# A change to a kernel

A Trainium2 kernel in Tile. Each change is traced through the code before it is run; then its result is given, and at the end why.

## The inputs

From the reference program:

~~~python
kernel_name = 'mk_adj_resnorm_d4_adj_64_5ce835'
~~~

The reference program's inputs, by name, type and shape:

~~~text
x: float32 [3327, 64]
adj: float32 [3327, 3327]
L0_gnn_t: float32 [1]
L1_gnn_att_W: float32 [128, 1]
L1_gnn_att_b: float32 [1]
L2_gnn_W: float32 [2, 128, 64]
L3_gnn_weight: float32 [64, 64]
L3_gnn_bias: float32 [64]
~~~

## The kernel

This version passes the check below. Parts that the changes do not touch are left out, as marked.

~~~python
from contextlib import ExitStack
import numpy as np
import concourse.bass as bass
import concourse.tile as tile
from concourse import mybir
from concourse.masks import make_identity
from concourse._compat import with_exitstack
F32 = mybir.dt.float32
BF16 = mybir.dt.bfloat16
I16 = mybir.dt.int16
I32 = mybir.dt.int32
AF = mybir.ActivationFunctionType
ALU = mybir.AluOpType
AX = mybir.AxisListType
PSUM = bass.MemoryType.PSUM
P = 128
N = 3327
NB = 26
NP = NB * P
D = 64
CW = 416
HALF = NP // 2
NBH = NB // 2
def slot(jb):
    return 2 * (jb % NBH) + jb // NBH
CPH = HALF // CW
QW = NP // 4
CPQ = QW // CW
EARLY = 4
LATE = 2
UNDER_WAY = 4
LN_EPS = 1e-5
MIN_NORM = 1e-15
ATANH_MAX = float(np.float32(1.0 - 1e-7))
# ... lines 35 to 38 left out
MIN_VAR = 1e-6
LOG_NORM = float(np.arctanh(np.float64(ATANH_MAX)))
CUBIC_LEAD = -0.4082944518361063
CUBIC_ROOT = -1.39229596292
CUBIC_SHIFT = 0.0453813261445
CUBIC_REST = 1.75705840270866
NEIGH = 100
GROUP = 3
# ... lines 47 to 52 stand in the diff
    tc: tile.TileContext,
    x_in: bass.AP,
    adjT: bass.AP,
    att_w: bass.AP,
    att_b: bass.AP,
    w2: bass.AP,
    w3: bass.AP,
    b3: bass.AP,
    out: bass.AP,
):
    nc = tc.nc
    const = ctx.enter_context(tc.tile_pool(name="const", bufs=1))
    small = ctx.enter_context(tc.tile_pool(name="small", bufs=2))
    xpool = ctx.enter_context(tc.tile_pool(name="xpool", bufs=2))
    early = ctx.enter_context(tc.tile_pool(name="early", bufs=1))
    dram = ctx.enter_context(tc.tile_pool(name="dram", bufs=1, space=bass.MemoryType.DRAM))
    x0 = xpool.tile([P, NB, D], F32, tag="x", name="x0")
    for h, queue in enumerate((nc.sync, nc.scalar)):
        queue.dma_start(
            x0[:, h::2, :], x_in[h * HALF : (h + 1) * HALF].rearrange("(c p) d -> p c d", p=P)
        )
    ident = const.tile([P, P], F32, name="ident")
    make_identity(nc, ident)
    lj = const.tile([P, NB, D], F32, name="lj")
    in_order = ExitStack()
    in_order.enter_context(
        tc.manual_schedule(
            engines={
                mybir.EngineType.PE, mybir.EngineType.Activation, mybir.EngineType.DVE,
                mybir.EngineType.Pool, mybir.EngineType.SP,
# ... lines 83 to 85 left out
    ones = const.tile([P, 1], F32, name="ones")
    nc.vector.memset(ones, 1.0)
    attw_dg = const.tile([P, 4], F32, name="attw_dg")
    nc.vector.memset(attw_dg, 0.0)
    attb_sb = const.tile([P, 1], F32, name="attb_sb")
# ... lines 91 to 96 left out
    nc.sync.dma_start(attb_sb, att_b.partition_broadcast(P))
    warm = const.tile([P, 1], F32, name="warm_r")
    nc.scalar.activation(warm, ones, AF.Sqrt)
    kept = {}
    for jb in range(NB - 1, NB - EARLY - 1, -1):
        kept[jb] = early.tile([P, NP], F32, name=f"kept_{jb}")
    def keep(blocks):
        for jb in blocks:
# ... lines 105 to 111 stand in the diff
    nc.gpsimd.memset(b3_sb, 0.0)
    attw_sb = const.tile([D, 2], F32, name="attw_sb")
    with nc.allow_non_contiguous_dma(reason="two short columns"):
        for h in range(2):
            rows = slice(h * D, (h + 1) * D)
            nc.sync.dma_start(
                w2_dg[rows, :, rows], w2.rearrange("k (t p) d -> p (k t) d", p=D)
            )
            nc.sync.dma_start(w3_dg[rows, rows], w3)
        nc.sync.dma_start(b3_sb[:D, :], b3.rearrange("(d o) -> d o", o=1))
        nc.sync.dma_start(attw_sb, att_w.rearrange("(t d) o -> d (t o)", d=D))
    real = const.tile([P, NB], F32, name="real")
# ... lines 124 to 127 left out
    )
    tri_f = const.tile([P, P], F32, name="tri_f")
    nc.gpsimd.memset(tri_f, -STEP)
    nc.gpsimd.affine_select(
        out=tri_f, in_=tri_f, compare_op=ALU.is_gt, fill=0.0, base=0,
        pattern=[[-1, P]], channel_multiplier=1,
    )
    nc.gpsimd.affine_select(
# ... lines 136 to 142 stand in the diff
        nc.vector.memset(center[rows, rows], -1.0 / D)
    nc.vector.tensor_tensor(center, center, ident, ALU.add)
    center_4 = center.unsqueeze(1).to_broadcast([P, 4, P])
    center2 = const.tile([P, D], F32, name="center2")
    nc.vector.tensor_tensor(center2, center[:, :D], center[:, D:], ALU.add)
    all_m = const.tile([P, P + 2], F32, name="all_m")
    nc.vector.tensor_copy(all_m[:, :P], ident)
    nc.vector.tensor_copy(all_m[:, P:], ident[:, D - 1 :: D])
    for h in range(2):
        rows, last = slice(h * D, (h + 1) * D), slice((h + 1) * D - 1, (h + 1) * D)
        nc.vector.tensor_scalar(all_m[rows, last], ident[rows, last], -1.0, None, ALU.add)
    but_last = const.tile([P, 2], F32, name="but_last")
# ... lines 155 to 157 left out
    tri = const.tile([P, P], BF16, name="tri")
    rest = const.tile([P, P], BF16, name="rest")
    def block(pool, jb, **kw):
        at = pool.tile([P, NP], F32, **kw)
        nc.sync.dma_start(at, adjT[jb * P : (jb + 1) * P, :])
        return at
    fours = [(g, min(4, NBH - g)) for g in range(0, NBH, 4)]
    threes = [(g, min(3, NBH - g)) for g in range(0, NBH, 3)]
    def bc(v, width=D):
        return v.unsqueeze(2).to_broadcast([P, NB, width])
    def stat(tag):
        return small.tile([P, NB], F32, tag=tag, name=tag)
    def dot(nat, a, b, tag):
        prod = nat.tile([P, NB, D], F32, tag="prod", name=f"prod_{tag}")
        if a is b:
            nc.scalar.activation(prod, a, AF.Square)
# ... lines 174 to 176 left out
        nc.vector.tensor_reduce(r, prod, axis=AX.X, op=ALU.add)
# ... lines 178 to 189 left out
    def layernorm(nat, h, xn):
        mean = stat("ln_mean")
        nc.vector.tensor_reduce(mean, h, axis=AX.X, op=ALU.add)
        nc.vector.tensor_scalar(mean, mean, 1.0 / D, None, ALU.mult)
        nc.vector.tensor_tensor(h, h, bc(mean), ALU.subtract)
        var = dot(nat, h, h, "ln_var")
        nc.vector.tensor_scalar(var, var, 1.0 / D, LN_EPS, ALU.mult, ALU.add)
        nc.vector.tensor_tensor(xn, h, bc(rsqrt(var, "ln")), ALU.mult)
    def to_columns(ps, src, width, dst, name):
        for g in range(0, NB, 4):
            n = min(4, NB - g)
            pt = ps.tile([P, 4 * P], F32, tag="pt", name=f"pt_{name}_{g}")
            for c in range(n):
                nc.tensor.transpose(pt[:width, c * P : (c + 1) * P], src[:, slot(g + c), :], ident)
            copy = nc.vector.tensor_copy if (g // 4) % 2 else nc.scalar.copy
            copy(dst[:width, g * P : (g + n) * P], pt[:width, : n * P])
    def by_half(v):
        return v.rearrange("p (n h) d -> p n h d", h=2)
    def stack_columns(ps, src, dst, name):
        pairs = by_half(src)
        for g in range(0, NBH, 4):
            n = min(4, NBH - g)
            pt = ps.tile([P, 4 * P], F32, tag="pt", name=f"pt_{name}_{g}")
            for c in range(n):
                nc.tensor.transpose(
                    pt[:, c * P : (c + 1) * P],
                    pairs[:, g + c].rearrange("p h d -> p (h d)"),
                    ident,
                )
            copy = nc.vector.tensor_copy if (g // 4) % 2 else nc.scalar.copy
            copy(dst[:, g * P : (g + n) * P], pt[:, : n * P])
    def to_rows(ps, src, width, name):
        per = 512 // width
        for g, n in ((0, 7), (7, 6), (13, 7), (20, 6)):
            pt = ps.tile([P, per, width], F32, tag="pr", name=f"pr_{name}_{g}")
            for c in range(n):
                nc.tensor.transpose(
                    pt[:, c, :], src[:width, (g + c) * P : (g + c + 1) * P], ident[:width, :width]
                )
            yield g, n, pt[:, :n, :]
    def layer_3_constants():
        nc.gpsimd.tensor_copy(tri, tri_f)
# ... lines 232 to 238 stand in the diff
        l3m = None
        in_order = ctx.enter_context(ExitStack())
        in_order.enter_context(tc.manual_schedule(engines={mybir.EngineType.PE}))
        steps = [(h, jb) for h in range(2) for jb in range(NB - 1, -1, -1)]
        mask, ws = {}, {}
        def masks(q):
            nonlocal l3m
            if l3m is None:
                more_ctx.close()
                l3m = ctx.enter_context(
                    tc.tile_pool(name="l3m", bufs=AHEAD + 3, reuse_waits="tile")
                )
            if q >= len(steps):
                return
            h, jb = steps[q]
            half = slice(h * HALF, (h + 1) * HALF)
            if jb in kept:
                at = kept[jb][:, half]
            else:
                at = l3w.tile([P, HALF], F32, tag="ah", bufs=4, name=f"ah_{h}_{jb}")
                nc.sync.dma_start(at, adjT[jb * P : (jb + 1) * P, half])
            mask[q] = l3m.tile([P, HALF], BF16, tag="mask", name=f"mask_{h}_{jb}")
            nc.vector.tensor_scalar(mask[q], at, 0.0, None, ALU.not_equal)
        groups = fours
        def to_stack(ps, src, dst, g, n, copy, name):
            pt = ps.tile([P, 4 * P], F32, tag="pt", name=f"pt_{name}_{g}")
            for c in range(n):
                nc.tensor.transpose(
                    pt[:, c * P : (c + 1) * P],
                    by_half(src)[:, g + c].rearrange("p h d -> p (h d)"), ident,
                )
            copy(dst[:, g * P : (g + n) * P], pt[:, : n * P])
        def node_products(ps, hT, w, g, n, name):
            pt = ps.tile([P, 4, 2, D], F32, tag="pn", name=f"pn_{name}_{g}")
            for c in range(n):
                nc.tensor.matmul(
                    pt[:, c].rearrange("p h d -> p (h d)"),
# ... lines 276 to 294 stand in the diff
                groups = fours if k else threes
                def top(i, copy=nc.vector.tensor_copy):
                    g, n = groups[i]
                    pn = node_products(l2p, hT, w2_dg[:, 2 * k, :], g, n, f"l2_{k}")
                    copy(by_half(hw)[:, g : g + n], pn)
                def bottom(c):
                    nc.tensor.matmul(
                        acc[c], w2_dg[:, 2 * k + 1, :], hT[:, c * CW : (c + 1) * CW],
                        start=c not in begun, stop=False, skip_group_check=True,
                    )
                    begun.add(c)
                def add(c, jb, last=False):
                    for h in range(2):
                        o = h * HALF + c * CW
                        nc.tensor.matmul(
                            acc[c][h * D : (h + 1) * D, :], hw[:, slot(jb), :],
                            blocks[jb][:, o : o + CW], start=c not in begun, stop=last,
                            skip_group_check=True,
# ... lines 313 to 322 stand in the diff
                    turned(0)
                    turned(1)
                    top(0, nc.scalar.copy)
                    turned(2)
                    top(1)
                    for c in range(CPH):
                        add(c, order[0])
                    turned(3)
                    top(2)
                    turned(4)
                    top(3)
                    for c in range(CPH):
                        add(c, order[1])
# ... lines 336 to 341 stand in the diff
                else:
                    top(0)
                    bottom(0)
                    bottom(1)
                    top(1)
                    bottom(2)
                    for c in range(CPH - 1):
                        add(c, order[0])
                    top(2)
                    bottom(CPH - 1)
                    add(CPH - 1, order[0])
# ... lines 353 to 355 left out
                for i, jb in enumerate(order):
                    if jb not in blocks:
                        if len(seen) % (UNDER_WAY + 2) < 2 and (k == 0 or len(seen) < 2):
                            blocks[jb] = held[jb] = block(more, jb, tag="bt", name=f"bt_l2_{k}_{jb}")
                        else:
                            blocks[jb] = block(strm, jb, tag="at", name=f"at_l2_{k}_{jb}")
                        seen[jb] = blocks[jb]
                    for c in range(CPH):
                        add(c, jb)
# ... lines 365 to 374 stand in the diff
        def count(c, mat, q, start):
            for e in range(2):
                of = slice((2 * c + e) * CW, (2 * c + e + 1) * CW)
                nc.tensor.matmul(
# ... lines 379 to 397 stand in the diff
            first = steps[q + 1][1] == NB - 1
            if not first:
                count(c, rest, q, False)
            count(c, tri, q + 1, first)
        def rsqrt_of(v, w):
            nc.vector.tensor_scalar(v, v, 1.0 / D, LN_EPS, ALU.mult, ALU.add)
            return rsqrt(v, "ln", w)
        def spread(v, n):
            return v.unsqueeze(2).to_broadcast([P, n, D])
        ahead_ctx.close()
        kept = {jb: at for jb, at in kept.items() if jb >= NB - EARLY}
        l3n = ctx.enter_context(tc.tile_pool(name="l3n", bufs=1, reuse_waits="tile"))
# ... lines 410 to 492 stand in the diff
        acc, later = {}, []
        def acc_tile(name):
            return l3a.tile([P, 2, 512], F32, tag="acc", name=name)
        def products(q, c):
            h, jb = steps[q]
            first, last = jb == NB - 1, jb == 0
            if first:
                acc[h, c] = acc_tile(f"acc3_{h}_{c}")[:, :, :CW]
            def high(q, c):
                for e in range(2):
                    nc.tensor.matmul(
                        acc[h, c][:, e, :], s12[:, slot(jb)].rearrange("p t d -> p (t d)"),
                        ws[q, c][:, e, :], start=first, stop=last,
                    )
            later.append((q, c))
            if not last:
                high(q, c)
            if c and (len(later) == 2 * GROUP or last):
                for ql, cl in later:
                    for e in range(2):
                        nc.tensor.matmul(
                            acc[h, cl][e * D : (e + 1) * D, e, :], s3[:, slot(steps[ql][1]), :],
                            ws[ql, cl][:, e, :], start=False, stop=False,
                        )
                later.clear()
                if last:
                    high(q, 0)
                    high(q, 1)
        def sums_out(h):
            accT = cols.tile([P, HALF], F32, tag="hT", name=f"accT_{h}")
            to = [
                accT[:, 2 * c * CW : 2 * (c + 1) * CW].rearrange("p (e k) -> p e k", e=2)
                for c in range(2)
            ]
            nc.scalar.activation(to[0], acc[h, 0], AF.Identity, bias=b3_sb)
            nc.vector.tensor_scalar(to[1], acc[h, 1], b3_sb, None, ALU.add)
            return accT
        def half_out(h, accT):
            pr = acc_tile(f"pr_o_{h}").rearrange("p e k -> p (e k)")[:, : NBH * D]
            pr = pr.rearrange("p (n d) -> p n d", d=D)
            xh, hh, sh = (by_half(t)[:, :, h] for t in (x3, hid, sq))
            for b in range(NBH):
                nc.tensor.matmul(
                    pr[:, b, :], accT[:, b * P : (b + 1) * P], center2, start=True, stop=True
                )
            v = small.tile([P, NBH], F32, tag="v_out", name=f"v_out_{h}")
            parts = (slice(0, 8), slice(8, NBH))
            yield
            for s in parts:
                nc.vector.tensor_tensor(hh[:, s], pr[:, s], xh[:, s], ALU.add)
                nc.scalar.activation(sh[:, s], hh[:, s], AF.Square)
            yield
            for s in parts:
                nc.vector.tensor_reduce(v[:, s], sh[:, s], axis=AX.X, op=ALU.add)
            yield
            r = rsqrt_of(v, NBH)
            yield
            for s in parts:
                nc.vector.tensor_tensor(
                    hh[:, s], hh[:, s], spread(r[:, s], s.stop - s.start), ALU.mult
                )
                o = h * HALF
                last = min(s.stop, (N - o) // P)
                nc.sync.dma_start(
                    out[o + s.start * P : o + last * P].rearrange("(c p) d -> p c d", p=P),
                    hh[:, s.start : last],
                )
                if last < s.stop:
# ... lines 561 to 582 stand in the diff
        def l1_stat(name):
            return l1.tile([P, NB], F32, name=name)
        aa, g1, ga, xn, rxn, gs, gs2, gk, lpn = (
            l1_stat(name) for name in ("aa", "g1", "ga", "xn", "rxn", "gs", "gs2", "gk", "lpn")
        )
        s, inv_s, gas, dl, al, xf, lf, rb = (
            l1_stat(name) for name in ("s", "inv_s", "gas", "dl", "al", "xf", "lf", "rb")
        )
# ... lines 591 to 593 left out
        flag = l1.tile([1, 1], I32, name="flag")
        xc = xpool.tile([P, NB, D], F32, tag="x", name="xc")
        vec, sca = nc.vector.tensor_tensor, nc.vector.tensor_scalar
        stt = nc.vector.scalar_tensor_tensor
        with tc.tile_pool(name="l1a", bufs=1) as l1a, tc.tile_pool(
            name="l1ap", bufs=1, space=PSUM
        ) as l1ap:
            v = l1a.tile([P, NB], F32, name="v")
            sums = l1a.tile([P, NB], F32, name="sums")
            sq = l1a.tile([P, NB, D], F32, name="sq_c")
            xT = l1a.tile([P, HALF], F32, name="xT_0")
            idle = l1ap.tile([P, 4 * P], F32, name="idle")
            for _ in range(3):
                nc.tensor.matmul(idle, ident, center_4, start=True, stop=True)
            pw = l1ap.tile([P, 4], F32, name="pw")
            attw_c = l1a.tile([P, 4], F32, name="attw_c")
            halves = (slice(0, None, 2), slice(1, None, 2))
            for h in halves:
                nc.vector.tensor_reduce(sums[:, h], x0[:, h, :], axis=AX.X, op=ALU.add)
            for h in halves:
                stt(
                    xc[:, h, :], sums[:, h].unsqueeze(2).to_broadcast([P, NBH, D]), -1.0 / D,
                    x0[:, h, :], op0=ALU.mult, op1=ALU.add,
                )
            for h, c in zip(halves, (x0, xc)):
                nc.gpsimd.tensor_tensor(
                    lj[:, h, : D - 1], c[:, h, : D - 1],
                    c[:, h, D - 1 : D].to_broadcast([P, NBH, D - 1]), ALU.subtract,
                )
            pr = l1ap.tile([P, NBH, 2, 2], F32, name="pr")
            turned = []
            for i, g in enumerate(range(0, NBH, 4)):
                n = min(4, NBH - g)
                pt = l1ap.tile([P, 4 * P], F32, tag="pt", bufs=4, name=f"pt_x_{g}")
                for k in range(n):
                    nc.tensor.transpose(
                        pt[:, k * P : (k + 1) * P],
                        by_half(x0)[:, g + k].rearrange("p h d -> p (h d)"), ident,
                    )
                if i == 1:
                    nc.tensor.matmul(pw, center, attw_dg, start=True, stop=True)
                    nc.scalar.copy(attw_c, pw)
                    for h in halves:
                        nc.scalar.activation(sq[:, h, :], xc[:, h, :], AF.Square)
                nc.scalar.copy(xT[:, g * P : (g + n) * P], pt[:, : n * P])
                turned.append((g, n))
            for h in halves:
                nc.vector.tensor_reduce(v[:, h], sq[:, h, :], axis=AX.X, op=ALU.add)
            sca(vq[:, 1], v, 0.81 / D, LN_EPS, ALU.mult, ALU.add)
            sca(vq[:, 0], v, MIN_VAR, None, ALU.max)
            sca(vq[:, 2], v, 0.81 / D - 0.81, LN_EPS, ALU.mult, ALU.add)
# ... lines 645 to 684 left out
        def near_sphere(mT, xm, sq_e, t_e):
            with tc.tile_pool(name="n1", bufs=1, reuse_waits="tile") as n1, tc.tile_pool(
                name="n1w", bufs=2, reuse_waits="tile"
            ) as n1w, tc.tile_pool(
                name="n1c", bufs=1, space=PSUM, reuse_waits="tile"
            ) as n1c, ExitStack() as pairs:
                first_ps = ExitStack()
                n1p = first_ps.enter_context(
                    tc.tile_pool(name="n1p", bufs=1, space=PSUM, reuse_waits="tile")
# ... lines 694 to 713 left out
                    at = n1w.tile([P, 2, 2 * CW], F32, tag="at", bufs=4, name=f"at1_{cp}_{jb}")
# ... lines 715 to 718 left out
                us, pqs, a_s, accs, copies, sums = {}, {}, {}, {}, [], []
                def attention(pair):
                    if pair >= len(tiles) // 2:
                        return
                    cp, jb, _ = tiles[2 * pair]
                    at, sl = load(cp, jb), slot(jb)
# ... lines 725 to 740 left out
                def products(t):
                    if t >= len(tiles):
                        return
                    cp, jb, ci = tiles[t]
                    ch = 2 * cp + ci
                    of = slice(jb % NBH * P, (jb % NBH + 1) * P)
                    pq = n1q.tile([P, 2, 512], F32, tag="pq", name=f"pq_{t}")[:, :, :CW]
                    for h in range(2):
                        rows = slice(h * D, (h + 1) * D)
                        nc.tensor.matmul(
                            pq[:, h, :], ljT[h != jb // NBH][rows, of],
                            riT[rows, ch * CW : (ch + 1) * CW], start=True, stop=True,
                        )
                    pqs[t] = pq
# ... lines 755 to 790 left out
                def left(pt, b, n):
                    for k in range(n):
                        sl = slot(b + k)
# ... lines 794 to 837 left out
                def made(pt, make, b, n):
                    dst, src = make(pt, b, n)
                    def copy(to=nc.scalar.copy):
                        to(dst, src)
                        if make is right and b < 9:
                            change_over(b, n)
                    return copy
                def rows_of_i(first, last):
                    sl = slice(2 * first, 2 * last)
# ... lines 847 to 851 left out
                def rows_of_sums(jb):
                    sl = slot(jb)
# ... lines 854 to 863 left out
                with tc.manual_schedule(
                    engines={
# ... lines 866 to 868 left out
                ):
                    copy = nc.vector.tensor_copy
# ... lines 871 to 898 left out
                    n1q = pairs.enter_context(
                        tc.tile_pool(name="n1q", bufs=3, space=PSUM, reuse_waits="tile")
# ... lines 901 to 951 left out
        def near_end(mT, xm, sq_e, t_e, x2):
            mul, add, sub = ALU.mult, ALU.add, ALU.subtract
            with tc.tile_pool(name="l1e", bufs=1) as l1e, tc.tile_pool(
                name="l1t", bufs=1, space=PSUM
            ) as l1t, tc.tile_pool(name="l1m", bufs=5, space=PSUM) as l1m:
# ... lines 957 to 968 left out
                def both(a, scalar, b, tag, op0, op1):
# ... lines 970 to 972 left out
                in_order = tc.manual_schedule(
                    engines={mybir.EngineType.PE, mybir.EngineType.Activation, mybir.EngineType.DVE}
# ... lines 975 to 1012 left out
                for g, n in threes[2:]:
                    sl = slice(2 * g, 2 * (g + n))
# ... lines 1015 to 1108 left out
        def any_norm(m, x1):
            keep((NB - 3, NB - 4))
            vec(x1, xc, bc(s), ALU.mult)
            with tc.tile_pool(name="g0", bufs=1) as g0:
# ... lines 1113 to 1123 left out
            pn = stat("pn")
# ... lines 1125 to 1132 left out
            with tc.tile_pool(name="g1", bufs=1) as gp:
# ... lines 1134 to 1144 left out
                with tc.tile_pool(name="g1a", bufs=1) as ga_, tc.tile_pool(
                    name="g1ap", bufs=2, space=PSUM
                ) as gap:
# ... lines 1148 to 1166 left out
                    pr = gap.tile([P, NB], F32, tag="prj", name="prj")
# ... lines 1168 to 1173 left out
                with tc.tile_pool(name="g1w", bufs=1) as gw, tc.tile_pool(
                    name="g1acc", bufs=1, space=PSUM
                ) as gacc, tc.tile_pool(name="g1p", bufs=2, space=PSUM) as gpp:
                    for q in range(NP // CW):
                        of = slice(q * CW, (q + 1) * CW)
                        acc = gacc.tile([D + 1, CW], F32, tag="acc", name=f"accg_{q}")
                        for jb in range(NB):
                            k = f"{q}_{jb}"
                            at = gw.tile([P, CW], F32, tag="at", bufs=2, name=f"atg_{k}")
# ... lines 1183 to 1226 left out
                        nc.vector.tensor_copy(mT[:, of], acc)
                with tc.tile_pool(name="g1t", bufs=2, space=PSUM) as gt:
                    for i, (g, n, pt) in enumerate(to_rows(gt, mT, D + 1, "m")):
                        copy = nc.vector.tensor_copy if i % 2 else nc.scalar.copy
                        copy(m[:, slot(g) : slot(g) + 2 * n - 1 : 2, :], pt)
        def any_end(m, x1, x2):
            with tc.tile_pool(name="l1e", bufs=1) as l1e:
# ... lines 1234 to 1243 left out
                nc.vector.tensor_tensor(u, u, tmp, ALU.subtract)
# ... lines 1245 to 1271 left out
                nc.vector.tensor_scalar(pf, rsqrt(on2, "on"), MAX_NORM, 1.0, ALU.mult, ALU.min)
                nc.vector.tensor_tensor(u, u, bc(pf), ALU.mult)
                nc.vector.tensor_tensor(u, u, x1, ALU.add)
                layernorm(l1e, u, x2)
        def blocks_ahead(arm):
            ahead_ctx = arm.enter_context(ExitStack())
            late = ahead_ctx.enter_context(
                tc.tile_pool(name="late", bufs=1, side="right", reuse_waits="tile")
            )
            strm = ahead_ctx.enter_context(
                tc.tile_pool(name="strm", bufs=UNDER_WAY, side="right", reuse_waits="tile")
            )
            all_kept, ready = dict(kept), {}
            for jb in range(UNDER_WAY):
                ready[jb] = block(strm, jb, tag="at", name=f"at_l2_0_{jb}")
# ... lines 1287 to 1296 stand in the diff
                    t_e = n1m.tile([P, 12], F32, name="t_e")
                    xm = x2.rearrange("p n d -> p (n d)")[:, : 3 * CW]
# ... lines 1299 to 1316 stand in the diff
    xp = np.zeros((NP, D), np.float32)
    xp[:N] = np.asarray(x)
    adjT = np.zeros((NP, NP), np.float32)
    adjT[:N, :N] = np.asarray(adj).T
    arrays = {
        "in_x": xp,
        "in_adjT": adjT,
        "in_att_w": np.ascontiguousarray(L1_gnn_att_W),
# ... lines 1325 to 1339 left out
~~~

## The check

Each version is built for the chip and then run in the instruction-level simulator with its race detector on. The run must end, and the outputs must be finite and agree with the reference within bounds. A version can fail by a data race, a semaphore race, a deadlock, NaN or inf, wrong values, a read of memory that it has not written, or a refusal by the build. The simulator fills memory that was never written with NaN and refuses most reads of bytes that still belong to an earlier tile. Tile gives a tile its slot at its first write; tiles of one tag take their slots in the order in which the code first writes them, while other ready work may be reordered; a deadlock over slots is found when the kernel is built. The race detector takes semaphore waits and drains, with what follows from them, as order. Queue order serves between TensorE's matmuls and transposes, except in the row-tile case below; on another engine it does not order a compute instruction's write after an earlier compute instruction's read, whatever the distance. It also counts as data races, when nothing orders them, two engines on one PSUM bank and 32-partition quadrant, reads included; two matmuls from different row tiles of one tiling mode into one bank and quadrant; and two Pool instructions in which different Q7 cores both read or both write the same 16 partitions, the cores being counted from each operand's start partition. A wait on an engine's compute instruction covers its earlier compute instructions. Most reads of SBUF or PSUM bytes last written under another tensor's name are refused, padding included.

## Change 1, to the kernel above

~~~diff
--- before.py
+++ after.py
@@ -47,6 +47,8 @@
 LEAD = 3
 AHEAD = 3
 STEP = float(2**7)
+ROOT_BITS = float(0x5F375A86)
+ROOT_FACTOR = -0.0263671875
 @with_exitstack
 def kernel_body(
     ctx: ExitStack,
@@ -105,7 +107,8 @@
             nc.sync.dma_start(kept[jb], adjT[jb * P : (jb + 1) * P, :])
     keep((NB - 1, NB - 2))
     w2_dg = const.tile([P, 4, P], F32, name="w2_dg")
-    w3_dg = const.tile([P, P], F32, name="w3_dg")
+    both_m = const.tile([P, 2 * P], F32, name="both_m")
+    w3_dg = both_m[:, P:]
     b3_sb = const.tile([P, 1], F32, name="b3_sb")
     nc.gpsimd.memset(w2_dg, 0.0)
     nc.gpsimd.memset(w3_dg, 0.0)
@@ -136,7 +139,7 @@
         out=tri_f, in_=tri_f, compare_op=ALU.not_equal, fill=NEIGH * STEP, base=0,
         pattern=[[-1, P]], channel_multiplier=1,
     )
-    center = const.tile([P, P], F32, name="center")
+    center = both_m[:, :P]
     nc.vector.memset(center, 0.0)
     for h in range(2):
         rows = slice(h * D, (h + 1) * D)
@@ -232,7 +235,7 @@
         nc.gpsimd.tensor_scalar(rest, tri_f, -1.0, -STEP, ALU.mult, ALU.add)
         nc.gpsimd.tensor_scalar(w3_dg, w3_dg, float(2**27), None, ALU.mult)
     @with_exitstack
-    def layers(ctx, x2, kept, ready, ahead_ctx, strm):
+    def layers(ctx, x2, x3, kept, ready, ahead_ctx, strm):
         cols = ctx.enter_context(tc.tile_pool(name="cols", bufs=2, reuse_waits="tile"))
         more_ctx = ExitStack()
         more = more_ctx.enter_context(tc.tile_pool(name="more", bufs=2, reuse_waits="tile"))
@@ -276,19 +279,21 @@
                     hT[:, (g + c) * P : (g + c + 1) * P], w, start=True, stop=True,
                 )
             return pt[:, :n]
-        x3 = xpool.tile([P, NB, D], F32, tag="x", name="x3")
-        hT = cols.tile([P, HALF], F32, tag="hT", name="hT_0")
-        with tc.tile_pool(
-            name="l2p", bufs=2, space=PSUM, reuse_waits="tile"
-        ) as l2p, tc.tile_pool(
-            name="l2a", bufs=CPH, space=PSUM, reuse_waits="tile"
-        ) as l2a, tc.manual_schedule(
-            engines={mybir.EngineType.DVE, mybir.EngineType.Activation}
-        ):
+        x2T = x3.rearrange("p n d -> p (n d)")
+        hT = x2T
+        l3c = ctx.enter_context(
+            tc.tile_pool(name="l3c", bufs=1, space=PSUM, reuse_waits="tile")
+        )
+        cnt = [l3c.tile([P, 2, 512], F32, name=f"cnt_{c}")[:, :, :CW] for c in range(2)]
+        acc = [cnt[c // 2][:, c % 2, :] for c in range(CPH)]
+        pinned = ctx.enter_context(ExitStack())
+        pinned.enter_context(
+            tc.manual_schedule(engines={mybir.EngineType.DVE, mybir.EngineType.Activation})
+        )
+        with tc.tile_pool(name="l2p", bufs=2, space=PSUM, reuse_waits="tile") as l2p:
             for k in range(2):
                 hw = lj
                 nxt = cols.tile([P, HALF], F32, tag="hT", name=f"hT_{k + 1}")
-                acc = [l2a.tile([P, CW], F32, tag="acc", name=f"acc2_{k}_{c}") for c in range(CPH)]
                 begun = set()
                 def turned(i):
                     to_stack(l2p, x2, hT, *groups[i], nc.scalar.copy, "x2")
@@ -313,10 +318,14 @@
                         )
                     begun.add(c)
                 stay = list(kept)
+                if k:
+                    stay.sort(key=lambda jb: jb >= NB - EARLY)
+                n_end = 3 if k else 2
+                stay, end = stay[:-n_end], stay[-n_end:]
                 others = [jb for jb in range(NB) if jb not in kept and jb not in ready]
-                share = -(-len(others) // (len(stay) - 2))
+                share = -(-len(others) // len(stay))
                 order = list(ready)
-                for i, jb in enumerate(stay[:-2]):
+                for i, jb in enumerate(stay):
                     order += [jb] + others[i * share : (i + 1) * share]
                 blocks = {**ready, **kept}
                 if k == 0:
@@ -336,6 +345,9 @@
                     top(4)
                     for c in range(CPH):
                         bottom(c)
+                    pw = l2p.tile([P, 4 * P], F32, tag="pt", name="pw_3")[:, :P]
+                    nc.tensor.matmul(pw, center, w3_dg, start=True, stop=True)
+                    nc.scalar.copy(w3_dg, pw)
                     warm_t = small.tile([P, 1], F32, tag="warm", name="warm_t")
                     nc.scalar.activation(warm_t, ones, AF.Tanh)
                     order = order[2:]
@@ -365,10 +377,14 @@
                     if k and jb in held and len(held) == 2:
                         for q in range(AHEAD + 3):
                             masks(q)
-                for c in range(CPH) if k == 0 else reversed(range(CPH)):
-                    for jb in stay[-2:]:
-                        add(c, jb, jb == stay[-1])
+                def chunk_end(c):
+                    for jb in end:
+                        add(c, jb, jb == end[-1])
                     nc.scalar.activation(nxt[:, c * CW : (c + 1) * CW], acc[c], AF.Tanh)
+                if k:
+                    break
+                for c in range(CPH):
+                    chunk_end(c)
                 last = sorted(list(seen)[-UNDER_WAY - 2 :], key=lambda jb: jb not in held)
                 ready = {jb: seen[jb] for jb in last}
                 hT = nxt
@@ -379,19 +395,18 @@
                     cnt[c][:, e, :], mat, mask[q][:, of], start=start,
                     stop=(mat is tri), skip_group_check=True,
                 )
-        def read(q):
+        def read(c, q, vector):
             if q >= len(steps):
                 return
             h, jb = steps[q]
-            for c in range(2):
-                w = l3w.tile(
-                    [P, 2, CW], BF16, tag=f"w{c}", bufs=LEAD + GROUP + 2, name=f"w_{h}_{jb}_{c}"
-                )
-                if c:
-                    nc.vector.tensor_scalar(w.bitcast(I16), cnt[c], 0.0, None, ALU.max)
-                else:
-                    nc.scalar.activation(w.bitcast(I16), cnt[c], AF.Relu)
-                ws[q, c] = w
+            w = l3w.tile(
+                [P, 2, CW], BF16, tag=f"w{c}", bufs=LEAD + GROUP + 2, name=f"w_{h}_{jb}_{c}"
+            )
+            if vector:
+                nc.vector.tensor_scalar(w.bitcast(I16), cnt[c], 0.0, None, ALU.max)
+            else:
+                nc.scalar.activation(w.bitcast(I16), cnt[c], AF.Relu)
+            ws[q, c] = w
         def advance(c, q):
             if q + 1 >= len(steps):
                 return
@@ -410,83 +425,126 @@
         hid = l3n.tile([P, NB, D], F32, name="hid")
         sq = l3n.tile([P, NB, D], F32, name="sq")
         var = stat("l_var")
-        xT = cols.tile([P, HALF], F32, tag="hT", name="xT_3")
         s12 = l3n.tile([P, NB, 2, D], BF16, name="s12")
         s3 = l3n.tile([P, NB, D], BF16, name="s3")
-        rr = lj
+        rr = sq
         l3w = ctx.enter_context(tc.tile_pool(name="l3w", bufs=2, reuse_waits="tile"))
-        l3c = ctx.enter_context(
-            tc.tile_pool(name="l3c", bufs=1, space=PSUM, reuse_waits="tile")
-        )
-        cnt = [l3c.tile([P, 2, 512], F32, name=f"cnt_{c}")[:, :, :CW] for c in range(2)]
-        with tc.tile_pool(name="l3t", bufs=4, space=PSUM, reuse_waits="tile") as l3t:
-            def ps(name):
-                return l3t.tile([P, 4 * P], F32, tag="ps", name=name)
-            def residual(g, n):
-                pr = ps(f"pr_h2_{g}")
-                for c in range(n):
-                    nc.tensor.matmul(
-                        pr[:, c * P : (c + 1) * P], hT[:, (g + c) * P : (g + c + 1) * P], center,
-                        start=True, stop=True,
-                    )
-                sl = slice(2 * g, 2 * (g + n))
-                nc.vector.tensor_tensor(
-                    hid[:, sl], pr[:, : n * P].rearrange("p (n d) -> p n d", d=D), x2[:, sl], ALU.add
+        y_all, e_all, p_all = (l3n.tile([P, NB], F32, name=f"root_{k}") for k in "yep")
+        parts = ((10, 3), (7, 3), (4, 3), (0, 4))
+        A, B, C, E = range(4)
+        both = {}
+        def slots(i):
+            g, n = parts[i]
+            return slice(2 * g, 2 * (g + n))
+        def halves(t):
+            return t.rearrange("p (n h) d -> p n h d", h=2)
+        def with_x2(c):
+            of = slice(c * CW, (c + 1) * CW)
+            nc.vector.tensor_tensor(nxt[:, of], nxt[:, of], x2T[:, of], ALU.add)
+        def finish(l3t, i):
+            g, n = parts[i]
+            pt = l3t.tile([P, 4, 2 * P], F32, tag="both", name=f"both_{i}")
+            for k in range(n):
+                nc.tensor.matmul(
+                    pt[:, k, :], nxt[:, (g + k) * P : (g + k + 1) * P], both_m,
+                    start=True, stop=True,
                 )
-                nc.scalar.activation(sq[:, sl], hid[:, sl], AF.Square)
-                nc.vector.tensor_reduce(var[:, sl], sq[:, sl], axis=AX.X, op=ALU.add)
-            def scaled(part):
-                sl = slice(2 * part[-1][0], 2 * (part[0][0] + part[0][1]))
-                r = rsqrt_of(var[:, sl], sl.stop - sl.start)
-                for g, n in part:
-                    s = slice(2 * g, 2 * (g + n))
-                    o = s.start - sl.start
-                    nc.vector.tensor_tensor(
-                        x3[:, s], hid[:, s], spread(r[:, o : o + 2 * n], 2 * n), ALU.mult
-                    )
-            def turned(g, n, copy):
-                pt = ps(f"pt_x3_{g}")
-                for c in range(n):
-                    nc.tensor.transpose(
-                        pt[:, c * P : (c + 1) * P],
-                        by_half(x3)[:, g + c].rearrange("p h d -> p (h d)"), ident,
-                    )
-                copy(xT[:, g * P : (g + n) * P], pt[:, : n * P])
-            def factor(g, n):
-                pn = ps(f"pn_l3_{g}")
-                for c in range(n):
-                    nc.tensor.matmul(
-                        pn[:, c * P : (c + 1) * P], xT[:, (g + c) * P : (g + c + 1) * P], w3_dg,
-                        start=True, stop=True,
-                    )
-                pn = pn[:, : n * P].rearrange("p (n d) -> p n d", d=D)
-                sl = slice(2 * g, 2 * (g + n))
-                nc.scalar.copy(s12[:, sl, 0, :], pn)
-                nc.vector.tensor_tensor(rr[:, sl], pn, s12[:, sl, 0, :], ALU.subtract)
-                nc.scalar.copy(s12[:, sl, 1, :], rr[:, sl])
-                nc.gpsimd.tensor_tensor(s3[:, sl], rr[:, sl], s12[:, sl, 1, :], ALU.subtract)
-            def counts(q):
-                read(q)
-                for c in range(2):
-                    advance(c, q)
-            last, second = fours[:1:-1], fours[1::-1]
-            for g, n in last + second:
-                residual(g, n)
-            scaled(last)
-            scaled(second)
-            for c in range(2):
-                count(c, tri, 0, True)
-            counts(0)
-            turned(*last[0], nc.scalar.copy)
-            turned(*last[1], nc.vector.tensor_copy)
-            counts(1)
-            factor(*last[0])
-            factor(*last[1])
-            turned(*second[0], nc.scalar.copy)
-            turned(*second[1], nc.vector.tensor_copy)
-            counts(2)
-            factor(*second[0])
-            factor(*second[1])
+            both[i] = [
+                pt[:, :n, o : o + P].rearrange("p n (h d) -> p n h d", h=2) for o in (0, P)
+            ]
+        def squares(i):
+            nc.scalar.activation(halves(sq[:, slots(i)]), both[i][0], AF.Square, scale=0.125)
+        def sums(i):
+            nc.vector.tensor_reduce(var[:, slots(i)], sq[:, slots(i)], axis=AX.X, op=ALU.add)
+        def roots(sl):
+            v, y, t, p = (t[:, sl] for t in (var, y_all, e_all, p_all))
+            tt, stt = nc.vector.tensor_tensor, nc.vector.scalar_tensor_tensor
+            nc.vector.tensor_scalar(v, v, LN_EPS, None, ALU.add)
+            nc.vector.tensor_scalar(
+                y.bitcast(I32), v.bitcast(I32), -0.5, ROOT_BITS, ALU.mult, ALU.add
+            )
+            tt(t, v, y, ALU.mult)
+            tt(t, t, y, ALU.mult)
+            stt(p, t, -10.0 / 3.0, t, op0=ALU.add, op1=ALU.mult)
+            stt(y, p, 5.0, y, op0=ALU.add, op1=ALU.mult)
+            tt(t, v, y, ALU.mult)
+            tt(t, t, y, ALU.mult)
+            stt(y, t, -3.0 / 0.140625, y, op0=ALU.add, op1=ALU.mult)
+        def scaled(i, src, dst):
+            n = parts[i][1]
+            r = halves(y_all[:, slots(i)].unsqueeze(2).to_broadcast([P, 2 * n, D]))
+            nc.vector.scalar_tensor_tensor(
+                halves(dst[:, slots(i)]), src, ROOT_FACTOR, r, op0=ALU.mult, op1=ALU.mult
+            )
+        def factor(i):
+            scaled(i, both[i][1], rr)
+        def x3_of(i):
+            scaled(i, both[i][0], x3)
+        def x3_later(i):
+            scaled(i, halves(x3[:, slots(i)]), x3)
+        def hid_out(i):
+            nc.scalar.copy(halves(x3[:, slots(i)]), both[i][0])
+        def first_part(i):
+            nc.scalar.copy(s12[:, slots(i), 0, :], rr[:, slots(i)])
+        def rest_of(i):
+            sl = slots(i)
+            nc.vector.tensor_tensor(rr[:, sl], rr[:, sl], s12[:, sl, 0, :], ALU.subtract)
+        def other_parts(i):
+            sl = slots(i)
+            nc.scalar.copy(s12[:, sl, 1, :], rr[:, sl])
+            nc.gpsimd.tensor_tensor(s3[:, sl], rr[:, sl], s12[:, sl, 1, :], ALU.subtract)
+        with tc.tile_pool(name="l3t", bufs=2, space=PSUM, reuse_waits="tile") as l3t:
+            chunk_end(3)
+            with_x2(3)
+            chunk_end(2)
+            with_x2(2)
+            finish(l3t, A)
+            squares(A)
+            chunk_end(1)
+            sums(A)
+            roots(slots(A))
+            factor(A)
+            with_x2(1)
+            finish(l3t, B)
+            squares(B)
+            x3_of(A)
+            sums(B)
+            first_part(A)
+            count(1, tri, 0, True)
+            read(1, 0, False)
+            rest_of(A)
+            chunk_end(0)
+            roots(slots(B))
+            with_x2(0)
+            other_parts(A)
+            finish(l3t, C)
+            count(0, tri, 0, True)
+            advance(1, 0)
+            squares(C)
+            read(0, 0, False)
+            factor(B)
+            x3_of(B)
+            first_part(B)
+            sums(C)
+            finish(l3t, E)
+            hid_out(C)
+            advance(0, 0)
+            rest_of(B)
+            read(1, 1, True)
+            squares(E)
+            hid_out(E)
+            advance(1, 1)
+            read(0, 1, False)
+            other_parts(B)
+            sums(E)
+            advance(0, 1)
+            roots(slice(0, 2 * sum(parts[C])))
+            read(1, 2, False)
+            advance(1, 2)
+            read(0, 2, False)
+            advance(0, 2)
+            factor(C)
+            factor(E)
         l3a = ctx.enter_context(
             tc.tile_pool(name="l3a", bufs=2, space=PSUM, reuse_waits="tile")
         )
@@ -561,22 +619,30 @@
                     nc.sync.dma_start(out[o + last * P :], hh[: N - o - last * P, last])
                 yield
         first_out = None
-        with tc.manual_schedule(engines={mybir.EngineType.DVE, mybir.EngineType.Activation}):
-            for q in range(LEAD, len(steps) + LEAD + 1):
-                read(q)
-                masks(q + AHEAD)
-                p = q - LEAD if q < NB + LEAD else q - LEAD - 1
-                for c in range(2):
-                    if q < len(steps):
-                        advance(c, q)
-                    if q != NB + LEAD:
-                        products(p, c)
-                if q == NB + LEAD - 1:
-                    accT = sums_out(0)
-                if q == NB + LEAD:
-                    first_out = half_out(0, accT)
-                if first_out is not None:
-                    next(first_out, None)
+        with_step = {
+            LEAD: lambda: (first_part(C), rest_of(C), other_parts(C)),
+            LEAD + 1: lambda: (first_part(E), rest_of(E), other_parts(E)),
+            LEAD + 2: lambda: x3_later(C),
+            LEAD + 3: lambda: x3_later(E),
+        }
+        for q in range(LEAD, len(steps) + LEAD + 1):
+            read(0, q, False)
+            read(1, q, True)
+            if q == NB + LEAD:
+                accT = sums_out(0)
+            masks(q + AHEAD)
+            with_step.pop(q, lambda: None)()
+            p = q - LEAD if q < NB + LEAD else q - LEAD - 1
+            for c in range(2):
+                if q < len(steps):
+                    advance(c, q)
+                if q != NB + LEAD:
+                    products(p, c)
+            if q == NB + LEAD:
+                first_out = half_out(0, accT)
+            if first_out is not None:
+                next(first_out, None)
+        pinned.close()
         for _ in half_out(1, sums_out(1)):
             pass
     with tc.tile_pool(name="l1", bufs=1) as l1:
@@ -1287,10 +1353,10 @@
             for jb in range(NB - EARLY - LATE, NB - EARLY):
                 all_kept[jb] = block(late, jb, name=f"kept_{jb}")
             return all_kept, ready, ahead_ctx, strm
+        x2 = xpool.tile([P, NB, D], F32, tag="x", name="x2")
         n_below = nc.values_load(flag[0:1, 0:1])
         with tc.If(n_below == 0) as norms:
             with ExitStack() as arm:
-                x2 = xpool.tile([P, NB, D], F32, tag="x", name="x2")
                 with tc.tile_pool(name="n1m", bufs=1) as n1m:
                     mT = n1m.tile([P, HALF], F32, name="mT")
                     sq_e = n1m.tile([P, 12, D], F32, name="sq_e")
@@ -1299,18 +1365,17 @@
                     near_sphere(mT, xm, sq_e, t_e)
                     blocks = blocks_ahead(arm)
                     near_end(mT, xm, sq_e, t_e, x2)
-                layers(x2, *blocks)
+                layers(x2, xc, *blocks)
         with norms.Else():
             with ExitStack() as arm:
                 x1 = xc
-                x2 = xpool.tile([P, NB, D], F32, tag="x", name="x2_any")
                 with tc.tile_pool(name="g1m", bufs=1) as g1m:
                     m = g1m.tile([P, NB, D + 1], F32, name="m")
                     any_norm(m, x1)
                     layer_3_constants()
                     blocks = blocks_ahead(arm)
                     any_end(m, x1, x2)
-                layers(x2, *blocks)
+                layers(x2, xc, *blocks)
 def kernel(x, adj, L0_gnn_t, L1_gnn_att_W, L1_gnn_att_b, L2_gnn_W, L3_gnn_weight, L3_gnn_bias):
     import concourse.bacc as bacc
     from concourse.bass_utils import run_bass_kernel_spmd
~~~

### Trace

1. Diff inventory.
- Two constants are added.
- `both_m` [P, 256] replaces `center` and `w3_dg`, which become its halves.
- `layers` takes `x3`, bound to `xc`; `hT_0` becomes `x2T`, a flat view of that tile.
- `l2a` goes. `cnt` (pool `l3c`, 4 banks) opens early and `acc[c]` is a bank of it.
- The DVE/Activation manual order spans layers 2 and 3 (`pinned`).
- `stay`/`end` splits; k=1 breaks before its chunk ends.
- `pw = center·w3_dg` is written back into `w3_dg`.
- `read` works per chunk.
- The l3t section is rewritten: tag `both`, bufs 2, two banks each; `rr = sq`; new root tiles.
- The main loop gains `with_step`, and `sums_out(0)` moves.
- `x2` is made once, outside the If.

2. PSUM room. `cnt_0` and `cnt_1` take 2 banks each, so 4. `l2p` has tags `pt` and `pn`, bufs 2, one bank each: 4, total 8. `pw_3` uses tag `pt`. Later `l3t` is [P,4,256] fp32 = 4096 bytes = 2 banks, times 2 = 4; then `l3a` 2×2 = 4. Each phase totals exactly 8 banks.

3. Block order. k=0: `kept` lists 25,24,23,22,20,21, so `stay`=[25,24,23,22] and `end`=[20,21]; 16 others, share 4; 4+4+16+2=26. k=1: the sort gives 20,21,25,24,23,22, `stay`=[20,21,25], `end`=[24,23,22]; ready 6, others 14, share 5; 6+3+14+3=26. No block is lost or doubled.

4. Do late chunk ends read freed blocks? `ahead_ctx.close()` now comes before `chunk_end(3)`. The blocks read are 24, 23, 22, all at least NB−EARLY, living in `early`. The sort exists for this. The closures `add`, `nxt`, `blocks` and `acc` still hold k=1's values, since `acc, later = {}, []` runs after the l3t section.

5. Bank sharing of `acc` and `cnt`. `acc[2]`, `acc[3]` are `cnt[1]`; `acc[0]`, `acc[1]` are `cnt[0]`. `count(1, tri, 0, True)` follows `chunk_end(3)` and `(2)`; `count(0, tri, 0, True)` follows `(1)` and `(0)`. The Tanh reads are dependencies on the same tile. Each count starts with `start=True` over 128 partitions of its bank, clearing layer 2's bits; the Trainium skill's PSUM page gives the zero region as bank × quadrants written, so the neighbouring bank is safe. At k=1, `begun` is fresh, so layer 2's second pass also begins with a clear.

6. `x3` and `x2T` are the same bytes in different layouts. `x3_of(A)`: slots 20..25, columns 1280..1663; these lie within chunk 3 (1248..1663), and `with_x2(3)` has read them. `x3_of(B)`: 896..1279, in chunks 2 and 3, both read. `hid_out(C)`: 512..895, chunks 1 and 2, read. `hid_out(E)`: 0..511, chunks 0 and 1; `with_x2(0)` is earlier. Layer 2's use of `x2T` as `hT` ends at k=0. No live column is overwritten.

7. Inputs of `finish`. A needs `nxt` 1280..1663 (chunk 3); B 896..1279 (chunks 2, 3); C 512..895 (1, 2); E 0..511 (0, 1). The `with_x2` calls precede each in the text and are tracked writes to `nxt`.

8. Slots of `both`, in pinned order. C takes A's slot: A's readers `squares(A)`, `factor(A)`, `x3_of(A)` all stand before `finish(l3t, C)`. E takes B's: `squares(B)`, `factor(B)`, `x3_of(B)` precede it. `factor(C)` and `factor(E)` come last, but nothing in l3t follows them. No wait points forward. Activation and DVE reads of one bank (`hid_out(C)`, `factor(C)`) are pairs within one tensor, which Tile serializes.

9. Count pipeline. Chunk 1: tri 0, read 0, advance 0, read 1, advance 1, read 2, advance 2; chunk 0 likewise. The loop enters at q=3 with `read(0, 3)`, `read(1, 3)`. The `w` tags have 8 buffers. `masks(6)` takes mask 0's slot of 6; its readers end at advance 0. Middle trip q=10 (mask 13 over mask 7, last read by advance 7): sound. At the tail, `read` and `advance` return on q beyond the steps.

10. Accumulators at the half change. At q=29 `sums_out(0)` reads `acc[0,·]`, then `pr_o_0` takes slot 0. At q=30 `acc[1,0]` takes slot 1, and `acc[1,1]` needs `pr` released by adds emitted at the end of q=30. Is that a cycle? Those DVE adds need only `pr`'s matmuls, issued at q=29, and the DVE work ahead of them, `read(1,30)` and `masks(33)`, needs counts of q=29 or older masks. No cycle, though PE waits there.

11. `s12`/`s3` timing. Steps p=0..2 use slots 25, 23, 21 (A); p=3..5 use 19, 17, 15 (B); p=6 uses 13 (C); p=9 uses 7 (E). C's parts are written at q=3 (p=0), E's at q=4. All are before use. `rr = sq` is written by `factor` after `sums` has read `sq`; `half_out` overwrites it only at q=30.

12. Arithmetic. `scale=0.125` makes the sum of squares a mean over 64. With t=vy², y·(t²−10t/3+5) is 8/3 of the third-order step y₁. Then t is 64/9 of t₁, and 3−t₁ = −0.140625(t−3/0.140625). Undoing: 0.5·0.375·(−0.140625) = −0.0263671875 = `ROOT_FACTOR`. The int32 bits pass through fp32, losing only low seed bits. `pw`: `center` is symmetric, so `center.T @ w3_dg` is centring followed by the scaled weights, and the 2^27 is already applied before `layers`. `roots(slice(0, 14))` covers slots of C and E.

13. Operands. `scaled` has at most one PSUM input, with `r` in SBUF; GpSimd touches only `rr`, `s12`, `s3` in SBUF. `both_m` is fully written: `center` memset on all columns, `w3_dg` memset on all columns.

14. `x2` outside the If: its first write lies inside each branch. `kept` tiles are likewise made before the If, and 23 and 22 are loaded by `keep` inside `any_norm`; the matching call in the other branch is left out. With `x3` gone from tag `x`, only x0, xc and x2 share two slots, so `xc` need not be given up.

15. Weighing. No fault was found. SBUF growth is three [P, 26] tiles. The riskiest new access is writing `x3` over `x2T`, closed by `with_x2(c)` preceding every overlapping `x3_of` and `hid_out`; next are the slot waits under pinned order. The version is expected to pass.

Verdict before the run: it passes the check (chance of passing: 80 in 100).

### Result

The version passed the check. It also gave the right result on a Trainium2 chip.

## Why change 1 passed

A near version deadlocked:

~~~text
DeadlockException: Deadlock detected!
Tile x3_2108 (needed by I-2124, InstTensorCopy from kernel.py::273) is waiting for a slot of tag 'x' of pool 'xpool' (bufs=2); all of that tag's slots are held by x2_265, xc_159.
Tile at_l2_0_6_2235 (needed by I-2236, InstDMACopy from kernel.py::165) is waiting for a slot of tag 'at' of pool 'strm' (bufs=4); all of that tag's slots are held by at_l2_0_0_1896, at_l2_0_1_1898, at_l2_0_2_1900, at_l2_0_3_1902.
Tile bt_l2_0_10_2283 (needed by I-2284, InstDMACopy from kernel.py::165) is waiting for a slot of tag 'bt' of pool 'more' (bufs=2); all of that tag's slots are held by bt_l2_0_4_2215, bt_l2_0_5_2225.
[cut]
~~~

From that version to this one:

~~~diff
--- before.py
+++ after.py
@@ -236,5 +236,5 @@
         nc.gpsimd.tensor_scalar(w3_dg, w3_dg, float(2**27), None, ALU.mult)
     @with_exitstack
-    def layers(ctx, x2, kept, ready, ahead_ctx, strm):
+    def layers(ctx, x2, x3, kept, ready, ahead_ctx, strm):
         cols = ctx.enter_context(tc.tile_pool(name="cols", bufs=2, reuse_waits="tile"))
         more_ctx = ExitStack()
@@ -280,5 +280,4 @@
                 )
             return pt[:, :n]
-        x3 = xpool.tile([P, NB, D], F32, tag="x", name="x3")
         x2T = x3.rearrange("p n d -> p (n d)")
         hT = x2T
@@ -429,5 +428,5 @@
         s12 = l3n.tile([P, NB, 2, D], BF16, name="s12")
         s3 = l3n.tile([P, NB, D], BF16, name="s3")
-        rr = lj
+        rr = sq
         l3w = ctx.enter_context(tc.tile_pool(name="l3w", bufs=2, reuse_waits="tile"))
         y_all, e_all, p_all = (l3n.tile([P, NB], F32, name=f"root_{k}") for k in "yep")
@@ -1355,8 +1354,8 @@
                 all_kept[jb] = block(late, jb, name=f"kept_{jb}")
             return all_kept, ready, ahead_ctx, strm
+        x2 = xpool.tile([P, NB, D], F32, tag="x", name="x2")
         n_below = nc.values_load(flag[0:1, 0:1])
         with tc.If(n_below == 0) as norms:
             with ExitStack() as arm:
-                x2 = xpool.tile([P, NB, D], F32, tag="x", name="x2")
                 with tc.tile_pool(name="n1m", bufs=1) as n1m:
                     mT = n1m.tile([P, HALF], F32, name="mT")
@@ -1367,9 +1366,8 @@
                     blocks = blocks_ahead(arm)
                     near_end(mT, xm, sq_e, t_e, x2)
-                layers(x2, *blocks)
+                layers(x2, xc, *blocks)
         with norms.Else():
             with ExitStack() as arm:
                 x1 = xc
-                x2 = xpool.tile([P, NB, D], F32, tag="x", name="x2_any")
                 with tc.tile_pool(name="g1m", bufs=1) as g1m:
                     m = g1m.tile([P, NB, D + 1], F32, name="m")
@@ -1378,5 +1376,5 @@
                     blocks = blocks_ahead(arm)
                     any_end(m, x1, x2)
-                layers(x2, *blocks)
+                layers(x2, xc, *blocks)
 def kernel(x, adj, L0_gnn_t, L1_gnn_att_W, L1_gnn_att_b, L2_gnn_W, L3_gnn_weight, L3_gnn_bias):
     import concourse.bacc as bacc
~~~

The place most likely to break was the early first write of `x3`. Layer 2's first `turned` copy fills `hT = x2T`, a view of `x3`, while `x2` is still being transposed.

The near version made `x3` a third live tile of tag `x`, which has two slots. Its message says `x3_2108` waits while `x2_265` and `xc_159` hold both. `x2` could not leave, being the source of those very transposes. `xc` could not leave either, likely because the later Else branch reads it through `x1 = xc`. The `at` and `bt` waits likely follow from the stalled layer.

The earlier kernel also took `x3` from `xpool`, but wrote it first in `scaled`, after every `residual` had read `x2`, so `x2`'s slot could serve.

`layers(x2, xc, *blocks)` removes the third tile: `x3` is `xc`'s own tile, with the accesses of both uses tracked under one name. The rule, that a tile needs a slot at its first write, comes from the check and the message.

`rr = sq` closes another fault (not run): with `rr = lj`, `factor(A)` would overwrite slots 20 to 25 of `hw` before `chunk_end(0)` reads 23 and 21 of them.

The trace in hindsight. Step 14 decided it: with `x3` out of tag `x`, "`xc` need not be given up". It did not add that the Else branch reads `xc`, nor that `x2` is still live when `x3` is first written. Recounted and correct: the 26 blocks of each pass (`order` with `end`), the column ranges of `x3`, the mask slots, `ROOT_FACTOR`.

Step 11 checked `rr` against `sums` but not why `lj` no longer serves: `chunk_end(0)` still reads `hw`. Step 12's scaling "before `layers`" is printed only for the Else branch; step 14 says its If-branch load is left out. The pass settles the doubt of step 10 about the accumulator slots; the chip result is a separate pass.

To carry over. When a change moves a tile's first write earlier, list which tiles of its tag are still live at that point, counting reads in a later Else branch, and check that a slot remains. When a buffer is reused as scratch, check the last reader of its old contents too.
